# A change to a kernel

A Trainium2 kernel in raw Bass for eight cores. Each change is traced through the code before it is run; then its result is given, and at the end why.

## The inputs

From the reference program:

~~~python
kernel_name = 'mk_seq_preln_d1_jaxref_1024_ce47e1'
~~~

The reference program's inputs, by name, type and shape, before any split over the cores:

~~~text
L0_attn_x: float32 [16, 2048, 1024]
L0_attn_Wq: float32 [1024, 1024]
L0_attn_Wk: float32 [1024, 1024]
L0_attn_Wv: float32 [1024, 1024]
L0_attn_Wf1: float32 [1024, 128]
L0_attn_Wf2: float32 [128, 1024]
L0_attn_Wbeta: float32 [1024, 8]
L0_attn_Wog1: float32 [1024, 128]
L0_attn_Wog2: float32 [128, 1024]
L0_attn_norm_w: float32 [1024]
L0_attn_Wo: float32 [1024, 1024]
L0_ffn_w1: float32 [1024, 4096]
L0_ffn_b1: float32 [4096]
L0_ffn_w2: float32 [4096, 1024]
L0_ffn_b2: float32 [1024]
~~~

## The kernel

This version passes the check below. Parts that the changes do not touch are left out, as marked.

~~~python
import numpy as np
import ml_dtypes
from contextlib import ExitStack
import concourse.bass as bass
import concourse.mybir as mybir
from concourse.bass_utils import run_bass_kernel_spmd
F32 = mybir.dt.float32
BF16 = mybir.dt.bfloat16
AF = mybir.ActivationFunctionType
ALU = mybir.AluOpType
BF = ml_dtypes.bfloat16
AX = mybir.AxisListType.X
BATCH, NCORES, SEQ, D, H, HD = 16, 8, 2048, 1024, 8, 128
C, MACRO, FFN = 64, 256, 4096
# ... lines 15 to 20 left out
U = 32
# ... lines 22 to 26 left out
def build_program():
# ... lines 28 to 32 left out
    wbf = {nm: nc.dram_tensor(f"wbf_{nm}", [128, 8 * D], BF16, kind="Internal")
           for nm in ("Wq", "Wk", "Wv", "Wo")}
    for nm, shp in (("w1", [D, FFN]), ("w2", [FFN, D])):
        wbf[nm] = nc.dram_tensor(f"wbf_{nm}", shp, BF16, kind="Internal")
# ... lines 37 to 42 left out
    rowpick = np.zeros((128, 8), dtype=BF)
    for hh in range(8):
        rowpick[hh, hh] = 1.0
        rowpick[32 + hh, hh] = 1.0
    c_rowpick = nc.inline_tensor(rowpick, name="c_rowpick")
    keep = np.ones((128, 8, C + 1), dtype=BF)
    keep[:, :, 0] = 0.0
    c_keep = nc.inline_tensor(keep.reshape(128, 8 * (C + 1)), name="c_keep")
    tosteps = np.zeros((128, 256), dtype=np.float32)
    for i in range(128):
# ... lines 53 to 58 stand in the diff
            return cx.enter_context(nc.sbuf_tensor(name, shape, dt))
        def sem(name):
            return ctx.enter_context(nc.semaphore(name))
        PS = [ctx.enter_context(nc.psum_tensor(f"PB{i}", [128, 512], F32)) for i in range(8)]
        ident = sb(ctx, "ident", [128, 128], BF16)
        W1q = [sb(ctx, f"W1_bf{i}", [128, 8 * D], BF16) for i in range(4)]
        e_w1 = [sem(f"e_w1_{i}") for i in range(4)]
# ... lines 66 to 68 left out
        bank_full = [sem(f"bank_full{i}") for i in range(8)]
        bank_read = [sem(f"bank_read{i}") for i in range(8)]
        RING_D, RING_C = (0, 1, 2), (3, 4, 5, 6, 7)
        USE, fills, turns = {}, [0] * 8, {}
        def next_bank(ring, *key):
            turn = turns.get(ring, 0)
            turns[ring] = turn + 1
            b = ring[turn % len(ring)]
            fills[b] += 1
            USE[key] = (b, fills[b])
            return b, fills[b]
        def valid(m):
            return 0 <= m < NMA
        d_const, d_small, d_x = sem("d_const"), sem("d_small"), sem("d_x")
        d_wa, d_wb, d_nw = sem("d_wa"), sem("d_wb"), sem("d_nw")
        d_wq0, d_wk0, d_wv0 = sem("d_wq0"), sem("d_wk0"), sem("d_wv0")
        d_wqs, d_wks, d_wos = sem("d_wqs"), sem("d_wks"), sem("d_wos")
        d_stage = [sem("d_stage0"), sem("d_stage1")]
        d_wvs, d_ffn, d_vh = sem("d_wvs"), sem("d_ffn"), sem("d_vh")
        d_x2 = [sem("d_x2a"), sem("d_x2b")]
        a_ln, a_sq, a_lam, a_e, a_dc, a_rv = (sem(n) for n in (
            "a_ln", "a_sq", "a_lam", "a_e", "a_dc", "a_rv"))
        a_s0b, a_ysq, a_rms, a_sp, a_z = (sem(n) for n in ("a_s0b", "a_ysq", "a_rms", "a_sp", "a_z"))
        v_set, v_wo, v_ln, v_xn, v_cmp, v_lm, v_el = (sem(n) for n in (
# ... lines 93 to 98 stand in the diff
            WA = W1q[0]
            WB = sb(ca, "WB", [128, 8 * D], BF16)
# ... lines 101 to 107 left out
            rowpick = sb(ca, "rowpick", [128, 8], BF16)
            keep = sb(ca, "keep", [128, 8 * (C + 1)], BF16)
            onescol = sb(ca, "onescol", [128, 1], BF16)
# ... lines 111 to 116 stand in the diff
            lncol = sb(ca, "lncol", [128, 32])
            q = W1q[1][:, 2048:4096]
# ... lines 119 to 123 left out
            lam = sb(ca, "lam", [128, U * (C + 1)])
            NE = 2
            E = [sb(ca, f"E{i}", [128, 8 * (C + 1)]) for i in range(NE)]
            Bt = [W1q[3][:, 0:4096], sb(ca, "Bt1", [128, U * 128], BF16)]
            Kt = W1q[2][:, 4096:8192]
            qd = [W1q[3][:, 4096:6144], sb(ca, "qd1", [128, U * C], BF16)]
# ... lines 130 to 132 left out
            TT = sb(ca, "TT", [128, U * 128], BF16)
# ... lines 134 to 138 left out
            cTf = sb(ca, "cTf", [128, 1024])
            Tl = sb(ca, "Tl", [128, 1024])
            tmp = sb(ca, "tmp", [128, 256])
            R = sb(ca, "R", [128, 16 * 128], BF16)
            W = sb(ca, "W", [128, 16 * 128], BF16)
# ... lines 144 to 147 left out
            ssc = sb(ca, "ssc", [128, 16])
            tosteps = sb(ca, "tosteps", [128, 256])
# ... lines 150 to 156 stand in the diff
                return t.rearrange("p (u w) -> p u w", w=w)
            M3, TT3, Tn3 = un(Mb, 128), un(TT[:], 128), un(Tn[:], 96)
            TT4 = TT[:].rearrange("p (u b h c) -> p u b h c", b=2, h=2, c=32)
            cN3, cT3, cM3 = un(cNf[:], 32), un(cTf[:], 32), un(cmpN, 32)
            lam3 = un(lam[:], C + 1)
            S3 = un(S0f[:], 128)
            S3b = un(S0b[:], 128)
# ... lines 164 to 252 left out
            def pe_v(e, d, i):
                s, j = i // 2, i % 2
                if i == 0:
                    if d == 0:
                        e.wait_ge(d_wv0, 16)
                    else:
                        e.wait_ge(d_wa, 32 * d)
                b, n = next_bank(RING_D, "v", d, i)
                e.wait_ge(bank_read[b], n - 1)
                for kk in range(8):
                    t = e.matmul(PS[b][:], lnT[:, kk * MACRO + s * 128:kk * MACRO + (s + 1) * 128],
                                 WA[:, kk * D + j * 512:kk * D + (j + 1) * 512],
                                 start=(kk == 0), stop=(kk == 7))
                t.then_inc(bank_full[b], 1)
# ... lines 267 to 286 left out
            def pe_steps(e, d):
                b, n = next_bank(RING_D, "cs", d)
                e.wait_ge(bank_read[b], n - 1)
                e.wait_ge(v_c, 3 * (d + 1))
                for c in range(2):
# ... lines 292 to 305 stand in the diff
                    if hp == 0:
                        e.wait_ge(v_sp, 2 * m + 2)
                        e.wait_ge(a_sp, 2 * m + 1)
                elif nm == "Z2":
                    ub, un_ = USE["U1", m, hp]
                    e.wait_ge(bank_read[ub], un_)
                    if hp == 0:
                        e.wait_ge(a_sp, 2 * m + 2)
                else:
                    zb, zn = USE["Z2", m, hp]
                    e.wait_ge(bank_read[zb], zn)
                    e.wait_ge(v_t21, 4 * m + hp + 1)
                for i in range(8):
                    u = 8 * hp + i
                    o = slice(i * 64, (i + 1) * 64)
                    if nm == "Z1":
                        t = e.matmul(PS[b][:, o], Mb[:, u * 128:(u + 1) * 128], TT4[:, u, :, 1, :],
                                     start=True, stop=True)
                    elif nm == "Z2":
                        t = e.matmul(PS[b][:, o], Mb[64:128, u * 128:(u + 1) * 128],
                                     TT[64:128, u * 128 + 64:(u + 1) * 128], start=True, stop=True)
                    else:
                        t = e.matmul(PS[b][0:96, o], Tn[:, u * 96:(u + 1) * 96],
                                     R[:, u * 64:(u + 1) * 64], start=True, stop=True)
                t.then_inc(bank_full[b], 1)
# ... lines 331 to 344 left out
            def pe_W(e, m, c):
                if c == 0:
                    e.wait_ge(d_vh, 64 * (m + 1))
                for g in range(4):
                    b, n = next_bank(RING_C, "W", m, c, g)
                    e.wait_ge(bank_read[b], n - 1)
                    rb, rn = USE["R", m, c, g]
# ... lines 352 to 395 left out
            def pe_lt(e, m):
                e.wait_ge(v_xn, 2 * (m + 1))
                for g in range(2):
# ... lines 399 to 401 left out
                    for i in range(8):
                        kk, s = 4 * g + i // 2, i % 2
                        t = e.transpose(psb(b)[:, i * 128:(i + 1) * 128],
                                        xn[:, s * D + kk * 128:s * D + (kk + 1) * 128], IDB)
                    t.then_inc(bank_full[b], 1)
            def pe_rs(e, m):
                b, n = next_bank(RING_C, "rs", m)
                e.wait_ge(bank_read[b], n - 1)
                for h in range(8):
                    e.wait_ge(a_ysq, 4 * m + h // 2 + 1)
# ... lines 412 to 418 stand in the diff
                    e.wait_ge(bank_read[b], n - 1)
                    for h2 in range(2):
                        h = 2 * hp + h2
                        t = e.matmul(PS[b][:, h2 * 256:(h2 + 1) * 256],
# ... lines 423 to 428 stand in the diff
                    e.wait_ge(bank_read[yb], yn_)
                for i in range(4):
                    s, j = i // 2, i % 2
                    b, n = next_bank(RING_D, "wo", m, i)
                    e.wait_ge(bank_read[b], n - 1)
                    for h in range(8):
                        t = e.matmul(PS[b][:], y[:, h * MACRO + s * 128:h * MACRO + (s + 1) * 128],
                                     WB[:, h * D + j * 512:h * D + (j + 1) * 512],
# ... lines 437 to 451 stand in the diff
                        for hp in range(4):
                            pe_merge(e, m, "U1", hp)
                    if vd:
                        pe_qk(e, d, "q", 1)
                    if vm:
                        for hp in range(4):
                            pe_merge(e, m, "Z2", hp)
                    if vd:
# ... lines 460 to 483 left out
                    if vm:
                        pe_W(e, m, 1)
                        pe_SO(e, m, 1)
                    if vn:
                        pe_Kt(e, n)
                    if vd:
                        pe_ss(e, d)
                        pe_fo(e, d)
# ... lines 492 to 506 stand in the diff
                e.wait_ge(d_x, 16 * (m + 1))
                for s in range(2):
                    for half in range(2):
                        c0 = s * D + half * 512
                        e.bn_stats(lncol[:, 12 * s + 6 * half:12 * s + 6 * half + 6],
# ... lines 512 to 515 left out
            def dve_norm(e, m):
                e.wait_ge(a_ln, 2 * (m + 1))
                if m:
# ... lines 519 to 525 stand in the diff
                                    ALU.subtract, ALU.mult).then_inc(v_xn, 1)
            def dve_lt(e, m):
                for g in range(2):
                    b, n = USE["lt", m, g]
                    e.wait_ge(bank_full[b], n)
                    e.tensor_copy(lnT[:, g * 1024:(g + 1) * 1024], psb(b)).then_inc(bank_read[b], 1)
            def dve_M(e, n):
                sb_, sn = USE["cs", n]
                e.wait_ge(bank_read[sb_], sn)
                for i in range(8):
                    b, f = USE["M", n, i]
                    e.wait_ge(bank_full[b], f)
                    if n:
                        zb, zn = USE["Z2", n - 1, i // 2]
                        e.wait_ge(bank_full[zb], zn)
# ... lines 541 to 543 left out
                    e.tensor_tensor(M3[:, u:u + 4, :], un(PS[b][:], 128), cb, ALU.mult).then_inc(bank_read[b], 1)
            def dve_mul(e, n, hp):
                us = slice(hp * 1024, (hp + 1) * 1024)
                ks = k[:, hp * 512:(hp + 1) * 512].rearrange("p (u t) -> p u t", t=C)
                k2 = ks.unsqueeze(3).broadcast_to((128, 8, C, 2))
# ... lines 549 to 554 left out
                if n == 1 and hp == 0:
                    e.wait_ge(d_wos, 48)
# ... lines 557 to 562 left out
                e.tensor_tensor(Bt[n % 2][:, us].rearrange("p (u t s) -> p u t s", t=C, s=2), k2,
                                two_steps(Em, 0, C), ALU.mult).then_inc(v_mul, 1)
                e.tensor_tensor(un(qd[n % 2][:, hp * 512:(hp + 1) * 512], C),
                                un(q[:, hp * 512:(hp + 1) * 512], C),
                                un(Em[:], C + 1)[:, :, 1:C + 1], ALU.mult).then_inc(v_mul, 1)
            def dve_Aq(e, n, hp):
# ... lines 569 to 574 left out
                e.tensor_tensor(un(Aq[:, hp * 512:(hp + 1) * 512], C), un(PS[b][:], C), mb,
                                ALU.mult).then_inc(bank_read[b], 1)
            def dve_compact(e, n):
# ... lines 578 to 580 left out
                if n:
                    e.wait_ge(a_sp, 2 * n)
                for b in range(4):
                    r = slice(32 * b, 32 * b + 32)
                    e.tensor_copy(cM3[r, :, :], M3[r, :, 32 * b:32 * b + 32]).then_inc(v_cmp, 1)
                e.wait_ge(v_cmp, 4 * (n + 1))
# ... lines 587 to 629 stand in the diff
                e.wait_ge(a_lam, 8 * d + 2 * hp + 2)
                e.tensor_tensor_scan(lam[:, sl], keep[:], lam[:, sl], 0.0, ALU.mult,
                                     ALU.add).then_inc(v_scan, 1)
# ... lines 633 to 639 left out
            def dve_c(e, d):
                eb, en = USE["be", d]
                e.wait_ge(bank_read[eb], en)
                e.tensor_scalar(ceb[:, 0:16], ceb[:, 0:16], 1.0, None, ALU.add).then_inc(v_c, 1)
# ... lines 644 to 647 left out
                e.scalar_tensor_tensor(ceb[:, 16:32], ssc[:], EPS_K, ceb[:, 0:16],
                                       ALU.add, ALU.mult).then_inc(v_ss, 1)
# ... lines 650 to 652 left out
                e.tensor_scalar(ceb[:, 16:32], ceb[:, 16:32], -2.0, None, ALU.mult).then_inc(v_c, 1)
# ... lines 654 to 659 left out
            def dve_merge(e, m, half):
                for hp in (2 * half, 2 * half + 1):
# ... lines 662 to 666 left out
                    e.tensor_copy(TT3[64:96, us, 96:128], p3[64:96, :, 32:64]).then_inc(bank_read[b], 1)
                    e.wait_ge(bank_read[b], n)
                    e.transpose(Tn3[32:64, us, 0:32], TT3[0:32, us, 32:64]).then_inc(v_t21, 1)
            def dve_R(e, m, c):
                p = 32 * (m % 3)
                for g in range(4):
                    b, n = USE["R", m, c, g]
                    e.wait_ge(bank_full[b], n)
                    if c == 0:
                        zb, zn = USE["U2", m, g]
                    else:
                        zb, zn = USE["W", m, 0, g]
                    e.wait_ge(bank_full[zb], zn)
                    cb = cc[:, p + 8 * g + c:p + 8 * g + 8:2].unsqueeze(2).broadcast_to((128, 4, 128))
                    e.tensor_tensor(un(R[:, g * 512:(g + 1) * 512], 128), un(PS[b][:], 128), cb,
                                    ALU.mult).then_inc(bank_read[b], 1)
            def dve_SO(e, m, c):
                for g in range(4):
                    b, n = USE["S", m, c, g]
                    e.wait_ge(bank_full[b], n)
                    if m or c:
                        e.wait_ge(g_dec, 4 * (2 * m + c - 1) + g + 1)
                    ss = S0f[:, g * 512:(g + 1) * 512]
                    e.tensor_tensor(ss, PS[b][:], ss, ALU.add).then_inc(bank_read[b], 1)
                    if g % 2:
                        half = g // 2
# ... lines 693 to 698 stand in the diff
                                ob, on = USE["wo", m - 1, 3]
                                e.wait_ge(bank_full[ob], on)
                        ya = y[:].rearrange("p (a c t) -> p a c t", c=2, t=C)[:, 8 * half:8 * half + 8, c, :]
                        ga = gate[:].rearrange("p (a c t) -> p a c t", c=2, t=C)[:, 8 * half:8 * half + 8, c, :]
                        e.scalar_tensor_tensor(ya, ga, 1.0, un(PS[b][:], C), ALU.add,
                                               ALU.mult).then_inc(bank_read[b], 1)
            def dve_hl(e, m):
# ... lines 706 to 709 left out
                else:
                    e.wait_ge(g_set, 5)
# ... lines 712 to 714 left out
            def dve_bc(e, m, hp):
                b, n = USE["bc", m, hp]
                e.wait_ge(bank_full[b], n)
                e.wait_ge(a_ysq, 4 * (m + 1))
                yh = y[:, hp * 512:(hp + 1) * 512]
                e.tensor_tensor(yh, PS[b][:], yh, ALU.mult).then_inc(bank_read[b], 1)
            def dve_wo(e):
                e.wait_ge(d_nw, 16)
                for kp in range(4):
# ... lines 724 to 730 stand in the diff
                e.wait_ge(v_wo, 4)
                e.memset(S0f[:], 0.0)
                e.memset(S0b[:], 0.0).then_inc(v_set, 1)
            def dve_a(e):
# ... lines 735 to 742 left out
                for it in range(-2, NMA):
                    m, n, d = it, it + 1, it + 2
                    vm, vn, vd, vl = valid(m), valid(n), valid(d), valid(it + 3)
# ... lines 746 to 751 left out
                    if vn:
                        dve_mul(e, n, 1)
                    if vm:
                        dve_merge(e, m, 1)
                    if vn:
                        dve_mul(e, n, 2)
# ... lines 758 to 778 stand in the diff
                        dve_hl(e, m)
# ... lines 780 to 808 stand in the diff
                e.wait_ge(a_ln, 2 * m + 1)
                if m:
# ... lines 811 to 867 left out
            def act_f2(e, d, hp):
                b, n = USE["f2", d, hp]
                e.wait_ge(bank_full[b], n)
                if d == 0 and hp == 0:
                    e.wait_ge(g_set, 1)
                l3 = lam3[:, 8 * hp:8 * hp + 8, 1:C + 1]
                e.activation(l3, un(PS[b][:], C), AF.Exp, scale=-1.0).then_inc(bank_read[b], 1)
# ... lines 875 to 885 left out
            def act_e(e, d, idx):
                hp, j = idx // 2, 8 * d + idx
                e.wait_ge(v_scan, 4 * d + hp + 1)
                if j >= NE:
                    jm, jh = (j - NE) // 8, (j - NE) % 8 // 2
                    if idx % 2:
                        e.wait_ge(g_mul, 4 * jm + jh + 1)
                    else:
                        e.wait_ge(v_mul, 8 * jm + 2 * jh + 2)
                e.activation(E[j % NE][:], lam[:, hp * 520:(hp + 1) * 520], AF.Exp,
                             scale=1.0 if idx % 2 else -1.0).then_inc(a_e, 1)
# ... lines 897 to 903 left out
            def act_clear(e, m):
                b, n = USE["U2", m, 3]
                e.wait_ge(bank_full[b], n)
                b, n = USE["W", m, 1, 3]
                e.wait_ge(bank_full[b], n)
                z3 = zcol[:].unsqueeze(2)
                e.copy(Tn3[32:64, :, 0:32], z3[32:64].broadcast_to((32, U, 32))).then_inc(a_z, 1)
                e.copy(TT3[0:32, :, 32:64], z3[0:32].broadcast_to((32, U, 32))).then_inc(a_z, 1)
# ... lines 912 to 918 stand in the diff
                    else:
# ... lines 920 to 930 stand in the diff
                    t = e.copy(dst[r, :, 32 * b:32 * b + 32], src[r, :, :])
                t.then_inc(a_sp, 1)
            def act_merge(e, m, nm, hp):
                b, n = USE[nm, m, hp]
                e.wait_ge(bank_full[b], n)
                if nm == "U2":
# ... lines 937 to 947 stand in the diff
                    e.copy(R[:, hp * 512:(hp + 1) * 512], PS[b][:]).then_inc(bank_read[b], 1)
            def act_W(e, m, c, g):
                b, n = USE["W", m, c, g]
                e.wait_ge(bank_full[b], n)
                if m or c:
                    pm, pc = (m, 0) if c else (m - 1, 1)
                    for key in (("S", pm, pc, g), ("O", pm, pc, g // 2)):
                        rb, rn = USE[key]
                        e.wait_ge(bank_full[rb], rn)
# ... lines 957 to 959 left out
                e.copy(W[:, g * 512:(g + 1) * 512], PS[b][:]).then_inc(bank_read[b], 1)
# ... lines 961 to 990 left out
            def act_out(e, m, i):
                b, n = USE["wo", m, i]
                e.wait_ge(bank_full[b], n)
                if i < 2:
# ... lines 995 to 1000 stand in the diff
            def act_a(e):
                e.wait_ge(v_set, 1)
                act_ln(e, 0)
# ... lines 1004 to 1020 stand in the diff
                            act_merge(e, m, "Z2", hp)
                    if vn:
                        act_e(e, n, 6)
                        act_e(e, n, 7)
                        act_dc(e, n)
                    if vm:
# ... lines 1027 to 1036 left out
                    for c in range(2):
# ... lines 1038 to 1044 left out
                        if vd:
                            act_k(e, d, 2 + c)
                    for hp in range(4):
                        if vn:
                            act_Kt(e, n, hp)
                        if vm:
# ... lines 1051 to 1056 stand in the diff
                    if vm:
                        act_rms(e, m)
                    if vd:
                        act_be(e, d)
# ... lines 1061 to 1069 stand in the diff
                us = slice(hp * 1024, (hp + 1) * 1024)
                ks = k[:, hp * 512:(hp + 1) * 512].rearrange("p (u t) -> p u t", t=C)
                k2 = ks.unsqueeze(3).broadcast_to((128, 8, C, 2))
# ... lines 1073 to 1079 left out
                e.tensor_tensor(Kt[:, us].rearrange("p (u t s) -> p u t s", t=C, s=2), k2,
                                two_steps(E[j % NE], 0, C), ALU.mult).then_inc(g_mul, 1)
            def pool_state(e, m, c):
# ... lines 1083 to 1086 left out
                for g in (1, 3):
# ... lines 1088 to 1091 left out
                    e.tensor_tensor(S3b[:, 4 * g:4 * g + 4, :], S3[:, 4 * g:4 * g + 4, :], dc(g),
                                    ALU.mult).then_inc(g_s0b, 1)
                for g in range(4):
# ... lines 1095 to 1099 left out
                    e.tensor_tensor(s3, s3, dc(g), ALU.mult).then_inc(g_dec, 1)
            def pool_v(e, d):
# ... lines 1102 to 1105 left out
                for s in range(2):
# ... lines 1107 to 1109 left out
                    v3 = un(v[:, s * D:(s + 1) * D], 128)
                    e.tensor_tensor(v3, v3, rv[:, p + 8 * s:p + 8 * s + 8].unsqueeze(2).broadcast_to((128, 8, 128)),
# ... lines 1112 to 1118 stand in the diff
            def pool_a(e):
                for dst, nm in ((WA, "Wq"), (WB, "Wk")):
                    e.dma_start(dst[:].rearrange("p (k j) -> p k j", k=8),
                                wh[nm].ap().rearrange("(k p) j -> p k j", p=128)
                                ).then_inc(d_wq0 if nm == "Wq" else d_wk0, 16)
                for dst, nm, w in ((Wf1, "Wf1", HD), (Wog1, "Wog1", HD), (Wbe, "Wbeta", H)):
                    e.dma_start(dst[:].rearrange("p (k j) -> p k j", k=8),
                                wh[nm].ap().rearrange("(k p) j -> p k j", p=128)).then_inc(d_small, 16)
                for dst, nm in ((Wf2, "Wf2"), (Wog2, "Wog2")):
                    e.dma_start(dst[:], wh[nm].ap()).then_inc(d_small, 16)
                e.memset(lam3[:, :, 0:1], 0.0).then_inc(g_set, 1)
                e.memset(Tn[:], 0.0)
                e.memset(RR[:], 0.0)
                e.memset(Vh[:], 0.0).then_inc(g_set, 4)
                e.memset(TT[:], 0.0).then_inc(g_set, 1)
                b, n = USE["q", 0, 3]
                e.wait_ge(bank_full[b], n)
                e.wait_ge(d_wqs, 16)
                e.dma_start(WA[:].rearrange("p (k j) -> p k j", k=8),
                            wh["Wv"].ap().rearrange("(k p) j -> p k j", p=128)).then_inc(d_wv0, 16)
                for it in range(-2, NMA):
                    m, n, d = it, it + 1, it + 2
                    vm, vn, vd = valid(m), valid(n), valid(d)
                    if it in (2, 5):
                        nm = "w1" if it == 2 else "w2"
                        e.dma_start(wbf[nm].ap(), wh[nm].ap()).then_inc(d_ffn, 16)
# ... lines 1145 to 1159 left out
            def sp_vh(e, n):
# ... lines 1161 to 1164 left out
                else:
                    e.wait_ge(g_set, 5)
# ... lines 1167 to 1176 left out
            def sp_w1(e):
                l = NMA - 1
                e.wait_ge(d_ffn, 32)
                for p in range(4):
# ... lines 1181 to 1190 left out
                    else:
                        keys = (("ss", l), ("R", l - 1, 1, 3), ("O", l - 1, 1, 1))
                    for key in keys:
                        b, n = USE[key]
                        e.wait_ge(bank_full[b], n)
                    e.dma_start(W1q[p][:].rearrange("p (k j) -> p k j", k=8),
                                wbf["w1"].ap()[:, p * 1024:(p + 1) * 1024].rearrange("(k p) j -> p k j", p=128)
                                ).then_inc(e_w1[p], 16)
# ... lines 1199 to 1205 stand in the diff
                sp_x(e, 1)
                e.wait_ge(d_wq0, 16)
                e.dma_start(wbf["Wq"].ap(), WA[:]).then_inc(d_wqs, 16)
                e.wait_ge(d_wk0, 16)
                e.dma_start(wbf["Wk"].ap(), WB[:]).then_inc(d_wks, 16)
                e.wait_ge(d_wv0, 16)
                e.dma_start(wbf["Wv"].ap(), WA[:]).then_inc(d_wvs, 16)
# ... lines 1213 to 1215 left out
                e.dma_start(WA[:], wbf["Wq"].ap()).then_inc(d_wa, 16)
# ... lines 1217 to 1219 left out
                for it in range(-1, NMA):
                    m, n, d = it, it + 1, it + 2
                    vm, vn, vd = valid(m), valid(n), valid(d)
                    if m == NMA - 1:
                        sp_w1(e)
                    if vd:
                        b, f = USE["q", d, 3]
                        e.wait_ge(bank_full[b], f)
                        e.dma_start(WA[:], wbf["Wv"].ap()).then_inc(d_wa, 16)
                    if vm and vd:
                        b, f = USE["k", d, 3]
                        e.wait_ge(bank_full[b], f)
                        if it == 0:
                            e.wait_ge(d_wks, 16)
                            e.wait_ge(d_wos, 48)
                        e.dma_start(WB[:], wbf["Wo"].ap()).then_inc(d_wb, 16)
                    if vn:
                        sp_vh(e, n)
                    if it == -1:
                        for kp in range(2, 4):
# ... lines 1240 to 1247 stand in the diff
                        e.dma_start(WA[:], wbf["Wq"].ap()).then_inc(d_wa, 16)
                    if valid(it + 4):
                        sp_x(e, it + 4)
                    if vm:
# ... lines 1252 to 1257 left out
                        if valid(it + 3):
                            b, f = USE["wo", m, 3]
                            e.wait_ge(bank_full[b], f)
                            e.dma_start(WB[:], wbf["Wk"].ap()).then_inc(d_wb, 16)
# ... lines 1262 to 1267 left out
        with ExitStack() as cb:
# ... lines 1269 to 1284 left out
            e_x = [sem(f"e_x{i}") for i in range(NX)]
            e_o = [sem(f"e_o{i}") for i in range(NX)]
            e_w = [sem(f"e_w{i}") for i in range(8)]
            e_b, e_c = sem("e_b"), sem("e_c")
            q_b, q_lt, q_h, q_y = (sem(n) for n in ("q_b", "q_lt", "q_h", "q_y"))
            u_set, u_b, u_ln, u_xn, u_lt, u_y = (sem(n) for n in ("u_set", "u_b", "u_ln", "u_xn", "u_lt", "u_y"))
# ... lines 1291 to 1402 left out
            def pe_ltb(e, m, g):
# ... lines 1404 to 1407 left out
                for i in range(8):
                    kk, s = 4 * g + i // 2, i % 2
# ... lines 1410 to 1484 left out
~~~

## The check

Each version is built for the chip and then run in the instruction-level simulator with its race detector on. The run must end, and the outputs must be finite and agree with the reference within bounds. A version can fail by a data race, a semaphore race, a deadlock, NaN or inf, wrong values, a read of memory that it has not written, or a refusal by the build. The simulator fills memory that was never written with NaN and refuses most reads of bytes that still belong to an earlier tile.

## Change 1, to the kernel above

~~~diff
--- before.py
+++ after.py
@@ -53,6 +53,10 @@
         tosteps[i // 2, i] = 1.0
         tosteps[64 + i // 2, 128 + i] = 1.0
     c_tosteps = nc.inline_tensor(tosteps, name="c_tosteps")
+    halves = np.zeros((128, 5), dtype=np.float32)
+    for i in range(128):
+        halves[i, i // 32 if i % 32 < 16 else 4] = 1.0
+    c_halves = nc.inline_tensor(halves, name="c_halves")
     c_ident32 = nc.inline_tensor(np.eye(32, dtype=np.float32), name="c_ident32")
     with ExitStack() as ctx:
         def sb(cx, name, shape, dt=F32):
@@ -93,6 +97,7 @@
             "v_set", "v_wo", "v_ln", "v_xn", "v_cmp", "v_lm", "v_el"))
         v_tr, v_sp, v_t21, v_scan, v_c, v_hl, v_ss, v_mul = (sem(n) for n in (
             "v_tr", "v_sp", "v_t21", "v_scan", "v_c", "v_hl", "v_ss", "v_mul"))
+        v_d16, v_n16, v_x21 = sem("v_d16"), sem("v_n16"), sem("v_x21")
         g_set, g_dec, g_s0b, g_v, g_t, g_mul = (sem(n) for n in (
             "g_set", "g_dec", "g_s0b", "g_v", "g_t", "g_mul"))
         with ExitStack() as ca:
@@ -111,6 +116,7 @@
             nw = sb(ca, "nw", [128, 8])
             epsc = sb(ca, "epsc", [128, 4])
             zcol = sb(ca, "zcol", [128, 1])
+            halves = sb(ca, "halves", [128, 5])
             xs = W1q[2][:, 0:4096].bitcast(F32)
             cNf = sb(ca, "cNf", [128, 1024])
             lnT = W1q[1][:, 0:2048]
@@ -150,7 +156,8 @@
             dcol = sb(ca, "dcol", [128, 96])
             rv = sb(ca, "rv", [128, 32])
             Mb = Mx[:].bitcast(BF16)
-            xn = cNf[:].bitcast(BF16)
+            xn = R[:]
+            cNb = tmp[:].bitcast(BF16)
             cmpN, Lm = cTf[:].bitcast(BF16)[:, 0:1024], cTf[:].bitcast(BF16)[:, 1024:2048]
             po = W[:].bitcast(F32)
             def un(t, w):
@@ -292,14 +299,37 @@
                     t = e.matmul(PS[b][:, c * 16:(c + 1) * 16], tosteps[:, c * 128:(c + 1) * 128],
                                  ceb[:, 16:32], start=True, stop=True)
                 t.then_inc(bank_full[b], 1)
+            def pe_Z16(e, n):
+                e.wait_ge(v_d16, n + 1)
+                if n:
+                    e.wait_ge(a_z, 3 * n)
+                for hp in range(4):
+                    b, f = next_bank(RING_C, "Z0", n, hp)
+                    e.wait_ge(bank_read[b], f - 1)
+                    for i in range(8):
+                        u = 8 * hp + i
+                        t = e.matmul(PS[b][:, i * 64:(i + 1) * 64], Mb[:, u * 128:(u + 1) * 128],
+                                     TT[:, u * 128:(u + 1) * 128].rearrange("p (b c) -> p b c", c=32)[:, :, 16:32],
+                                     start=True, stop=True)
+                    t.then_inc(bank_full[b], 1)
+            def pe_V16(e, n):
+                e.wait_ge(v_n16, n + 1)
+                b, f = next_bank(RING_C, "V0", n)
+                e.wait_ge(bank_read[b], f - 1)
+                for hp in range(4):
+                    zb, zn = USE["Z0", n, hp]
+                    e.wait_ge(bank_read[zb], zn)
+                for u in range(U):
+                    t = e.matmul(PS[b][:, u * 16:(u + 1) * 16],
+                                 (R, W)[u // 16][:, u % 16 * 128:(u % 16 + 1) * 128],
+                                 cNb[:, u * 16:(u + 1) * 16], start=True, stop=True)
+                t.then_inc(bank_full[b], 1)
             def pe_merge(e, m, nm, hp):
                 b, n = next_bank(RING_C, nm, m, hp)
                 e.wait_ge(bank_read[b], n - 1)
                 if nm == "Z1":
                     if hp == 0:
                         e.wait_ge(v_sp, 2 * m + 1)
-                        if m:
-                            e.wait_ge(a_z, 3 * m)
                 elif nm == "U1":
                     zb, zn = USE["Z1", m, hp]
                     e.wait_ge(bank_read[zb], zn)
@@ -412,7 +442,7 @@
                     t = e.matmul(PS[b][:, 0:MACRO], rowsum[:, 127 - h:255 - h],
                                  R[:, h * MACRO:(h + 1) * MACRO], start=(h == 0), stop=(h == 7))
                 t.then_inc(bank_full[b], 1)
-            def pe_out(e, m):
+            def pe_bc(e, m):
                 e.wait_ge(v_hl, 2 * (m + 1))
                 for hp in range(4):
                     b, n = next_bank(RING_D, "bc", m, hp)
@@ -423,6 +453,7 @@
                                      rowpick[:, h:h + 1].broadcast_to((128, 128)), RR[:],
                                      start=True, stop=True)
                     t.then_inc(bank_full[b], 1)
+            def pe_wo(e, m):
                 e.wait_ge(d_wb, 16 * (2 * min(m, NMA - 3) + 1))
                 for hp in range(4):
                     yb, yn_ = USE["bc", m, hp]
@@ -437,15 +468,12 @@
                                      start=(h == 0), stop=(h == 7))
                     t.then_inc(bank_full[b], 1)
             def pe_a(e):
-                e.wait_ge(d_const, 16 * 6)
+                e.wait_ge(d_const, 16 * 7)
                 e.wait_ge(v_set, 2)
                 pe_lt(e, 0)
                 for it in range(-2, NMA):
                     m, n, d = it, it + 1, it + 2
                     vm, vn, vd = valid(m), valid(n), valid(d)
-                    if vm:
-                        for hp in range(4):
-                            pe_merge(e, m, "Z1", hp)
                     if vd:
                         pe_qk(e, d, "q", 0)
                     if vm:
@@ -492,15 +520,26 @@
                     if vm:
                         pe_rs(e, m)
                     if vd:
-                        for i in range(4):
+                        for i in range(3):
                             pe_v(e, d, i)
+                    if vn:
+                        pe_Z16(e, n)
+                    if vd:
+                        pe_v(e, d, 3)
                         pe_be(e, d)
                         for hp in range(4):
                             pe_f2(e, d, hp)
+                    if vn:
+                        pe_V16(e, n)
                     if valid(it + 3):
                         pe_lt(e, it + 3)
                     if vm:
-                        pe_out(e, m)
+                        pe_bc(e, m)
+                    if vn:
+                        for hp in range(4):
+                            pe_merge(e, n, "Z1", hp)
+                    if vm:
+                        pe_wo(e, m)
                     if vd:
                         pe_steps(e, d)
             def dve_stats(e, m):
@@ -519,7 +558,11 @@
                     b, n = USE["lt", m - 1, 1]
                     e.wait_ge(bank_full[b], n)
                 if valid(m - 3):
-                    e.wait_ge(a_sp, 2 * (m - 3) + 1)
+                    b, n = USE["rs", m - 3]
+                    e.wait_ge(bank_full[b], n)
+                if valid(m - 2):
+                    b, n = USE["V0", m - 2]
+                    e.wait_ge(bank_full[b], n)
                 for s in range(2):
                     e.tensor_scalar(xn[:, s * D:(s + 1) * D], xs[:, s * D:(s + 1) * D],
                                     lncol[:, 24 + 2 * s:25 + 2 * s], lncol[:, 30 + s:31 + s],
@@ -587,43 +630,77 @@
                 e.transpose(Lm, cmpN.rearrange("p (u j) -> p j u", u=U)).then_inc(v_lm, 1)
                 e.wait_ge(v_lm, n + 1)
                 e.wait_ge(g_t, 2 * (n + 1))
+            def pairs(a, off, c, i):
+                return bass.AP(a.tensor, a.offset + off, [list(a.ap[0]), [16 * 33, 2], c, i])
             def elim(e, n, lo, hi):
-                T3 = Tl[:].rearrange("p (c i) -> p c i", c=32)
                 for j in range(lo, hi):
-                    nr = 31 - j
-                    t3 = tmp[:, 0:(j + 1) * nr].rearrange("p (c i) -> p c i", c=j + 1)
-                    lj = Lm[:, 32 * j + j + 1:32 * j + 32].unsqueeze(1).broadcast_to((128, j + 1, nr))
-                    tj = T3[:, 0:j + 1, j:j + 1].broadcast_to((128, j + 1, nr))
+                    w, nr = j + 1, 15 - j
+                    t3 = tmp[:, 0:2 * w * nr].rearrange("p (h c i) -> p h c i", h=2, c=w)
+                    lj = pairs(Lm, 32 * j + j + 1, [0, w], [1, nr])
+                    tj = pairs(Tl[:], j, [32, w], [0, nr])
+                    ti = pairs(Tl[:], j + 1, [32, w], [1, nr])
                     if j:
-                        e.wait_ge(v_el, 62 * n + 2 * j)
+                        e.wait_ge(v_el, 30 * n + 2 * j)
                     e.tensor_tensor(t3, tj, lj, ALU.mult).then_inc(v_el, 1)
-                    e.wait_ge(v_el, 62 * n + 2 * j + 1)
-                    e.tensor_tensor(T3[:, 0:j + 1, j + 1:32], T3[:, 0:j + 1, j + 1:32], t3,
-                                    ALU.add).then_inc(v_el, 1)
+                    e.wait_ge(v_el, 30 * n + 2 * j + 1)
+                    e.tensor_tensor(ti, ti, t3, ALU.add).then_inc(v_el, 1)
             def dve_lanes_out(e, n):
-                e.wait_ge(v_el, 62 * (n + 1))
+                e.wait_ge(v_el, 30 * (n + 1))
                 e.transpose(cTf[:].rearrange("p (u i) -> p i u", u=U),
                             Tl[:].rearrange("p (c i) -> p i c", c=32)).then_inc(v_tr, 1)
-                if valid(n + 2):
-                    b, f = USE["lt", n + 2, 1]
-                    e.wait_ge(bank_full[b], f)
+                if n:
+                    e.wait_ge(a_sp, 2 * n - 1)
                 e.transpose(cNf[:].rearrange("p (u j) -> p j u", u=U), Tl[:]).then_inc(v_tr, 1)
-                e.wait_ge(v_tr, 2 * n + 1)
+                e.wait_ge(v_tr, 3 * n + 1)
                 if n:
                     b, f = USE["W", n - 1, 1, 3]
                     e.wait_ge(bank_full[b], f)
                 else:
                     e.wait_ge(g_set, 6)
-                for b in (1, 3):
+                for b in range(4):
                     r = slice(32 * b, 32 * b + 32)
-                    t = e.tensor_copy(TT3[r, :, 32 * b:32 * b + 32], cT3[r, :, :])
-                t.then_inc(v_sp, 1)
-                e.wait_ge(v_tr, 2 * n + 2)
+                    t = e.tensor_copy(TT3[r, :, 32 * b + 16:32 * b + 32], cT3[r, :, 16:32])
+                t.then_inc(v_d16, 1)
+                e.wait_ge(v_tr, 3 * n + 2)
+                e.tensor_copy(un(cNb, 16), cN3[:, :, 0:16]).then_inc(v_n16, 1)
+            def dve_Z16(e, n):
+                if valid(n + 1):
+                    b, f = USE["lt", n + 1, 1]
+                    e.wait_ge(bank_full[b], f)
+                if n:
+                    b, f = USE["rs", n - 1]
+                    e.wait_ge(bank_full[b], f)
+                    for key in (("S", n - 1, 1, 3), ("O", n - 1, 1, 1)):
+                        b, f = USE[key]
+                        e.wait_ge(bank_full[b], f)
+                hb = halves[:, 0:4].unsqueeze(1).unsqueeze(3).broadcast_to((128, 8, 4, 16))
+                for hp in range(4):
+                    b, f = USE["Z0", n, hp]
+                    e.wait_ge(bank_full[b], f)
+                    z = (R, W)[hp // 2][:].rearrange("p (u b c) -> p u b c", b=4, c=32)
+                    e.tensor_tensor(z[:, hp % 2 * 8:hp % 2 * 8 + 8, :, 16:32],
+                                    PS[b][:].rearrange("p (u b c) -> p u b c", b=4, c=16), hb,
+                                    ALU.mult).then_inc(bank_read[b], 1)
+            def dve_x21(e, n):
+                b, f = USE["V0", n]
+                e.wait_ge(bank_full[b], f)
+                e.wait_ge(v_tr, 3 * n + 2)
+                c21 = cN3[:, :, 0:16]
+                e.scalar_tensor_tensor(c21, un(PS[b][:], 16), halves[:, 4:5], c21, ALU.mult,
+                                       ALU.add).then_inc(bank_read[b], 1)
+                e.wait_ge(bank_read[b], f)
+                e.wait_ge(v_d16, n + 1)
+                e.transpose(cTf[:], cNf[:]).then_inc(v_tr, 1)
                 if n:
                     b, f = USE["U2", n - 1, 3]
                     e.wait_ge(bank_full[b], f)
                 else:
                     e.wait_ge(g_set, 5)
+                e.wait_ge(v_tr, 3 * n + 3)
+                for b in (1, 3):
+                    r = slice(32 * b, 32 * b + 32)
+                    t = e.tensor_copy(TT3[r, :, 32 * b:32 * b + 32], cT3[r, :, :])
+                t.then_inc(v_sp, 1)
                 e.tensor_copy(Tn3[0:32, :, 0:32], cN3[0:32, :, :]).then_inc(v_sp, 1)
             def dve_scan(e, d, hp):
                 sl = slice(hp * 8 * (C + 1), (hp + 1) * 8 * (C + 1))
@@ -693,6 +770,8 @@
                         b, n = USE["O", m, c, half]
                         e.wait_ge(bank_full[b], n)
                         if c == 0 and half == 0:
+                            if m == 0:
+                                e.wait_ge(d_wos, 48)
                             gb, gn = USE["gt", m, 3]
                             e.wait_ge(bank_read[gb], gn)
                             if m:
@@ -724,7 +803,7 @@
                     e.wait_ge(d_stage[kp % 2], 16 * (kp // 2 + 1))
                     for k2 in range(2):
                         kk = 2 * kp + k2
-                        dst = Bt[1][:, kk * D:(kk + 1) * D] if kk < 4 else (R, W)[kk // 2 - 2][:, k2 * D:(k2 + 1) * D]
+                        dst = Bt[1][:, kk * D:(kk + 1) * D] if kk < 4 else (y, qd[1])[kk // 2 - 2][:, k2 * D:(k2 + 1) * D]
                         t = e.tensor_scalar(dst, (S0f if kp % 2 == 0 else gate)[:, k2 * D:(k2 + 1) * D],
                                             nw[:, kk:kk + 1], 0.5, ALU.mult, ALU.mult)
                     t.then_inc(v_wo, 1)
@@ -758,21 +837,22 @@
                         dve_mul(e, n, 3)
                         dve_M(e, n)
                         dve_compact(e, n)
-                    if vm:
-                        dve_R(e, m, 0)
-                    if vn:
-                        elim(e, n, 0, 3)
-                    if vm:
-                        dve_SO(e, m, 0)
-                        dve_R(e, m, 1)
-                        dve_SO(e, m, 1)
+                    for c in range(2):
+                        if vm:
+                            dve_R(e, m, c)
+                        if vn:
+                            elim(e, n, 3 * c, 3 * c + 3)
+                        if vm:
+                            dve_SO(e, m, c)
                     if vn:
                         for hp in range(4):
                             dve_Aq(e, n, hp)
                     if vd:
                         dve_ss(e, d)
                     if vn:
-                        elim(e, n, 3, 17)
+                        elim(e, n, 6, 15)
+                        dve_lanes_out(e, n)
+                        dve_Z16(e, n)
                     if it == -1:
                         dve_wo(e)
                     if vm:
@@ -780,29 +860,17 @@
                     if vl:
                         dve_norm(e, it + 3)
                     if vn:
-                        elim(e, n, 17, 19)
+                        dve_x21(e, n)
                     if vl:
                         dve_lt(e, it + 3)
-                    for half in range(2):
-                        if vm:
-                            dve_bc(e, m, 2 * half)
-                            dve_bc(e, m, 2 * half + 1)
-                        if vn and half == 0:
-                            elim(e, n, 19, 22)
-                    for half in range(2):
-                        if vd:
-                            dve_scan(e, d, 2 * half)
-                            dve_scan(e, d, 2 * half + 1)
-                        if vn and half == 0:
-                            elim(e, n, 22, 26)
-                    if vd:
+                    if vm:
+                        for hp in range(4):
+                            dve_bc(e, m, hp)
+                    if vd:
+                        for hp in range(4):
+                            dve_scan(e, d, hp)
                         dve_c(e, d)
-                    if vn:
-                        elim(e, n, 26, 31)
-                    if vd:
                         dve_steps(e, d)
-                    if vn:
-                        dve_lanes_out(e, n)
             def act_ln(e, m):
                 e.wait_ge(v_ln, 6 * (m + 1))
                 e.activation(lncol[:, 28:30], lncol[:, 25:29:2], AF.Ln, bias=epsc[:, 0:1]).then_inc(a_ln, 1)
@@ -912,7 +980,8 @@
                 e.copy(TT3[0:96, :, 96:128], z3[0:96].broadcast_to((96, U, 32))).then_inc(a_z, 1)
             def act_spread_T(e, n, which):
                 if which == "n":
-                    e.wait_ge(v_tr, 2 * n + 2)
+                    b, f = USE["V0", n]
+                    e.wait_ge(bank_read[b], f)
                     if n:
                         b, f = USE["U2", n - 1, 3]
                         e.wait_ge(bank_full[b], f)
@@ -920,11 +989,10 @@
                         e.wait_ge(g_set, 5)
                     dst, src, blocks = Tn3, cN3, (1, 2)
                 else:
-                    if n:
-                        b, f = USE["W", n - 1, 1, 3]
+                    e.wait_ge(v_tr, 3 * n + 3)
+                    for hp in range(4):
+                        b, f = USE["Z0", n, hp]
                         e.wait_ge(bank_full[b], f)
-                    else:
-                        e.wait_ge(g_set, 6)
                     dst, src, blocks = TT3, cT3, (2, 0)
                 for b in blocks:
                     r = slice(32 * b, 32 * b + 32)
@@ -937,11 +1005,12 @@
                     e.copy(TT3[0:64, 8 * hp:8 * hp + 8, 64:128],
                            un(PS[b][:], 64)[0:64, :, :]).then_inc(bank_read[b], 1)
                 else:
-                    if nm == "Z1" and hp == 0 and m == 0:
-                        e.wait_ge(d_wos, 48)
-                    if nm == "Z1" and hp == 0 and m:
-                        rb, rn = USE["rs", m - 1]
+                    if nm == "Z1" and hp == 0:
+                        rb, rn = USE["V0", m]
                         e.wait_ge(bank_full[rb], rn)
+                        if valid(m + 2):
+                            rb, rn = USE["lt", m + 2, 1]
+                            e.wait_ge(bank_full[rb], rn)
                     if nm == "Z2":
                         ub, un_ = USE["U1", m, hp]
                         e.wait_ge(bank_full[ub], un_)
@@ -995,6 +1064,9 @@
                     for key in (("S", m, 1, 2 * i), ("S", m, 1, 2 * i + 1), ("O", m, 1, i)):
                         rb, rn = USE[key]
                         e.wait_ge(bank_full[rb], rn)
+                    if valid(m + 1):
+                        rb, rn = USE["V0", m + 1]
+                        e.wait_ge(bank_full[rb], rn)
                 else:
                     e.wait_ge(d_x2[i % 2], 16 * (2 * m + 1))
                 e.copy(po[:, (i % 2) * 512:(i % 2 + 1) * 512], PS[b][:]).then_inc(bank_read[b], 1)
@@ -1004,17 +1076,8 @@
                 for it in range(-2, NMA):
                     m, n, d = it, it + 1, it + 2
                     vm, vn, vd = valid(m), valid(n), valid(d)
-                    if vm:
-                        act_spread_T(e, m, "n")
                     if vn:
-                        act_e(e, n, 0)
-                        act_e(e, n, 1)
-                    if vm:
-                        for hp in range(4):
-                            act_merge(e, m, "Z1", hp)
-                        act_spread_T(e, m, "t")
-                    if vn:
-                        for idx in range(2, 6):
+                        for idx in range(6):
                             act_e(e, n, idx)
                     if vm:
                         for hp in range(4):
@@ -1051,6 +1114,9 @@
                             act_ysq(e, m, hp)
                     if vd:
                         act_fo(e, d)
+                    if vm and valid(m + 1):
+                        act_clear(e, m)
+                    if vd:
                         act_v(e, d)
                     if valid(it + 3):
                         act_ln(e, it + 3)
@@ -1061,9 +1127,12 @@
                         for hp in range(4):
                             act_f2(e, d, hp)
                         act_rv(e, d)
-                    if vm:
-                        if valid(m + 1):
-                            act_clear(e, m)
+                    if vn:
+                        act_spread_T(e, n, "n")
+                        act_spread_T(e, n, "t")
+                        for hp in range(4):
+                            act_merge(e, n, "Z1", hp)
+                    if vm:
                         for i in range(4):
                             act_out(e, m, i)
             def pool_mul(e, n, hp):
@@ -1112,7 +1181,7 @@
                                     ALU.mult).then_inc(g_v, 1)
             def pool_lane_init(e, n):
                 if n:
-                    e.wait_ge(v_tr, 2 * n)
+                    e.wait_ge(v_tr, 3 * n - 1)
                 e.memset(Tl[:], 0.0).then_inc(g_t, 1)
                 e.wait_ge(g_t, 2 * n + 1)
                 e.memset(Tl[:, 0:1024:33], 1.0).then_inc(g_t, 1)
@@ -1199,7 +1268,7 @@
             def sync_a(e):
                 sp_x(e, 0)
                 for dst, src in ((ident, c_ident), (mask, c_mask), (rowsum, c_rowsum),
-                                 (rowpick, c_rowpick), (keep, c_keep), (tosteps, c_tosteps)):
+                                 (rowpick, c_rowpick), (keep, c_keep), (tosteps, c_tosteps), (halves, c_halves)):
                     e.dma_start(dst[:], src.ap()).then_inc(d_const, 16)
                 e.dma_start(nw[:], wh["norm_w"].ap().rearrange("(k p) -> p k", p=128),
                             allow_slow_non_contiguous=True).then_inc(d_nw, 16)
@@ -1240,8 +1309,8 @@
                             sp_wo(e, kp)
                         e.wait_ge(v_wo, 4)
                         e.dma_start(wbf["Wo"].ap()[:, 0:4 * D], Bt[1][:]).then_inc(d_wos, 16)
-                        e.dma_start(wbf["Wo"].ap()[:, 4 * D:6 * D], R[:]).then_inc(d_wos, 16)
-                        e.dma_start(wbf["Wo"].ap()[:, 6 * D:8 * D], W[:]).then_inc(d_wos, 16)
+                        e.dma_start(wbf["Wo"].ap()[:, 4 * D:6 * D], y[:]).then_inc(d_wos, 16)
+                        e.dma_start(wbf["Wo"].ap()[:, 6 * D:8 * D], qd[1][:]).then_inc(d_wos, 16)
                     if valid(d + 1):
                         b, f = USE["v", d, 3]
                         e.wait_ge(bank_full[b], f)
~~~

### Trace

1. The hunks, in order.
- `halves` [128,5] f32: column b is 1 where p//32==b and p%32<16; column 4 is 1 where p%32>=16. It gets a DRAM constant, an SBUF tile and one more `d_const` DMA.
- New semaphores `v_d16`, `v_n16` and `v_x21`; the last is not used in the printed hunks.
- `xn` moves from `cNf` to `R`; `cNb` is `tmp` seen as bf16.
- `pe_Z16` and `pe_V16` are new, taking four banks and one bank of RING_C per n. The `a_z` wait moves from Z1 to `pe_Z16`.
- `pe_out` splits into `pe_bc` and `pe_wo`; Z1 of n moves before `pe_wo`.
- `dve_norm` waits on "rs" and "V0".
- `elim` handles two 16-wide blocks, 15 steps, 30 `v_el` per n.
- `dve_lanes_out`, `dve_Z16` and `dve_x21` write `cTf`, `cNf`, `TT`, `cNb`, `R`, `W` and `Tn`; `v_tr` is 3 per n.
- `dve_wo` stages in `y` and `qd[1]` instead of `R` and `W`; the `d_wos` wait moves to `dve_SO`.
- ACT: spreads, Z1 and clear are re-ordered; `act_out` waits on "V0".
- Pool waits `v_tr >= 3n-1`; SP's Wo stores read `y` and `qd[1]`.

2. Constants. SP issues 7 DMAs on `d_const`, and PE waits `16 * 7`. DVE reads `halves` in `dve_Z16` after `bank_full` of "Z0", which PE raises after its own `d_const` wait. Closed.

3. `elim`. Is the pair access in bounds? For h=1 the offset 16*33=528 is element (16,16) of `Tl`. At j=0, w=1 and nr=15; at j=7, 2*8*8=128 elements of `tmp`'s 256; at j=14, w=15 and nr=1, so 30. The last `Lm` index is 528+32*14+15=991, below 1024. Ranges 0..3, 3..6 and 6..15 give 15 steps and 30 increments, matching `30 * (n + 1)`. `Lm` goes through a bf16 bitcast; a handle carries its dtype, so `a.tensor` should keep bf16. Closed, with a small residue.

4. `v_tr`. For n=0 the waits are 1, 2 and 3; for n=1 they are 4, 5 and 6. Pool waits `3 * n - 1`, which is 2 at n=1: both transposes that read `Tl` are done. `cNf` is rewritten after `a_sp >= 2n-1`, the "n" spread of n-1; `cTf` is protected by compact's `a_sp >= 2n`. Closed.

5. `cNb` and `tmp`. 512 bf16 fill the 256 f32 exactly. PE reads them in V0(n); DVE's next `elim` follows `dve_x21(n)`, which waits on V0(n). Closed.

6. `xn` in `R`. `dve_norm(it+3)` waits rs(it) and V0(it+1). `dve_Z16(n)` waits lt(n+1) and rs(n-1). ACT's Z1 copy into `R` waits V0(m) and lt(m+2). Every hand-over of `R` is ordered.

7. `po` in `W`. `act_out(m)` waits V0(m+1) for i<2, and later pieces follow on the same queue. `dve_Z16(n)` waits S(n-1,1,3) and O(n-1,1,1), after ACT's `W` writes of that macro. Whether those waited for the output DMA stands in left-out lines 957 to 959.

8. Wo staging. `y` takes 2048 columns and `qd[1]` 32*64=2048. SP stores them after `v_wo >= 4`. DVE writes `y` in SO(0) after the new `d_wos >= 48`, and `qd[1]` at n==1 after the printed `d_wos` wait. Closed for both. A consequence remains: `R` and `W` are no longer filled by `dve_wo`. Who fills `W` before its first read?

9. First trip for `W`: it=-2 has vn false, so nothing of Z16 runs. At it=-1, n=0, `dve_Z16(e, 0)` views `z` as (u, b=4, c=32) and writes only `z[..., :, 16:32]`: for hp 2 and 3, u 0..15 of `W`, columns 16..31 of every 32. Columns 0..15 of each group are not written by it.

10. The reader: `pe_V16(e, 0)` uses `(R, W)[u // 16][:, u % 16 * 128:(u % 16 + 1) * 128]` as stationary operand, all 128 columns. For u=16 it reads `W[:, 0:128]`, including 0..15, 32..47, 64..79 and 96..111. For u<16 the same columns of `R` hold the normalised x written by `dve_norm`, finite. For `W`, the printed writers are `act_W` (first at m=0, it=0), `act_out` via `po` (first at it=0), and the old `dve_wo`, now gone from `W` and in any case placed after `dve_Z16` on DVE. `pool_a` clears `lam3`, `Tn`, `RR`, `Vh` and `TT`, not `W`; `dve_wo` clears `S0f` and `S0b`. Lines 735 to 742 of `dve_a` are left out; no printed line shows a clear of `W` there.

11. Could the unwanted columns be harmless? A stationary column p gives output row p, so the unwritten columns land in rows with p%32<16. `dve_x21` multiplies those by `halves[:, 4:5]`, which is 0 there, then adds `c21`. With finite leftovers that works, which suits later n. At n=0 the bytes are the NaN fill, and NaN times 0 is NaN, so `cNf` rows 0..15 of each block for u 16..31 become NaN and go on into `Tn` and `TT`. The zero factor does not rescue the read.

12. Remaining place: stale `TT` in Z16. `act_clear` clears `TT3[0:32, :, 32:64]` and `TT3[0:96, :, 96:128]`, while U2 writes `TT3[0:64, ..., 64:128]`. So rows 0..63 of columns 64..95 stay from n-1. The old Z1 took only `TT4[:, u, :, 1, :]`, blocks 1 and 3; `pe_Z16` also takes block 2, columns 80..95. For kept rows p 64..79 the stale rows k<64 count wherever `M[k,p]` is not zero. Whether M is masked above the diagonal rests on `cb` in left-out lines 541 to 543; the wait on "cs" there suggests step coefficients rather than a mask. This is a possible wrong value, but only from n=1.

13. Deadlock. PE order is v(0..2), Z16, v3, be, f2, V16, lt, bc, Z1, wo, steps. DVE order is lanes_out, Z16, hl, norm, x21, lt, bc, scan. Z16 needs `v_d16` and, for n>0, `a_z >= 3n`, which ACT gives in `act_clear(m)`, now before `act_v`. No cycle appears.

14. Weighing: the read of never-written columns of `W` by V0 at n=0 comes on every schedule and first, in iteration -1. The stale block of `TT` comes later and depends on unseen lines. The forecast is a read of unwritten memory, which would show itself as the NaN fill; the reserve is a clear of `W` in the left-out lines.

Verdict before the run: it reads memory that it has not written, or goes out of bounds (chance of passing: 14 in 100).

### Result

The version read memory that it had not written, or went out of bounds.

~~~text
RuntimeError: Attempt to read data for sbuf tensor W (id: 49) accessed memory that's partially uninitialized
~~~

## Trying a fix

Steps 9 to 11 found it: `sbuf tensor W` is "partially uninitialized" when V0 of n=0 reads it. A fill must precede `dve_Z16`; Pool's existing `g_set` chain orders one. The stale block 2 of `TT` from step 12 is cleared too.

~~~diff
--- before.py
+++ after.py
@@ -978,4 +978,5 @@
                 e.copy(Tn3[32:64, :, 0:32], z3[32:64].broadcast_to((32, U, 32))).then_inc(a_z, 1)
                 e.copy(TT3[0:32, :, 32:64], z3[0:32].broadcast_to((32, U, 32))).then_inc(a_z, 1)
+                e.copy(TT3[0:64, :, 64:96], z3[0:64].broadcast_to((64, U, 32)))
                 e.copy(TT3[0:96, :, 96:128], z3[0:96].broadcast_to((96, U, 32))).then_inc(a_z, 1)
             def act_spread_T(e, n, which):
@@ -1200,4 +1201,5 @@
                 e.memset(RR[:], 0.0)
                 e.memset(Vh[:], 0.0).then_inc(g_set, 4)
+                e.memset(W[:], 0.0)
                 e.memset(TT[:], 0.0).then_inc(g_set, 1)
                 b, n = USE["q", 0, 3]
~~~

Pool clears W before the increment that brings `g_set` to 6, for which `dve_lanes_out(0)` waits, so `dve_Z16(0)` and V0 follow the clear. The new ACT copy precedes the last `a_z` increment, so Z16 finds block 2 clean and no count changes. No space is added. The remaining risk is a wrong value, race or slot cycle in left-out lines that the first failure hid. Chance of passing: 70 in 100.

The patched version passed the check.

The run confirms that a full clear of `W` cures the refused read; it was not run on a chip. The clear could also stand before the memset of `Vh`. The second hunk rests on left-out lines: whether stale `TT` rows ever reach a kept result depends on whether `M` is masked. It adds one ACT copy per macro, for m with a valid m+1, and no wait.

## Why change 1 failed

The rule is the check's own: memory that a matmul reads as an operand must be written before it is read, even where a later factor of 0 would discard the result. Before the change no V0 existed, and the printed writer `act_W` fills `W` in whole groups of 512 columns.

On a chip the leftover bytes of `W` are arbitrary; finite ones would vanish, while NaN or inf would survive the multiplication into `cNf`. Harm is possible but not certain; not run.

The trace in hindsight. Steps 9 and 10 decided it. One forecast was off: step 14 expected the read to show itself as the NaN fill, and the simulator refused the read itself, so the NaN of step 11 was never seen. Recounted: `v_el` 30 per n, `v_tr` 3 per n, a largest `Lm` index of 991 and `cNb` of 512 bf16 all hold.

On step 12: the patched version clears rows 0..63 of columns 64..95, so its pass does not tell whether the stale block would have mattered. Step 7 left the output DMA's wait to left-out lines, and step 13 judged deadlock from partly printed queues; the patched version ran through both. The reserve in step 14, an unseen clear of `W`, is refuted by the message.

To carry over. When a change makes a matmul read whole tiles of a reused buffer of which it writes only some columns, find who wrote the remaining columns before the first trip; a later multiplication by 0 does not excuse unwritten bytes.
